# A change to a kernel

A Trainium2 kernel in raw Bass. Each change is traced through the code before it is run; then its result is given, and at the end why.

## The inputs

From the reference program:

~~~python
kernel_name = 'mk_seq_preln_d1_jaxref_r8_b95a69'
~~~

The reference program's inputs, by name, type and shape:

~~~text
L0_attn_x: float32 [4, 512, 128]
L0_attn_ln_g: float32 [128]
L0_attn_ln_b: float32 [128]
L0_attn_W_in: float32 [128, 512]
L0_attn_conv_w: float32 [256, 4]
L0_attn_conv_b: float32 [256]
L0_attn_W_xp: float32 [256, 40]
L0_attn_W_dt: float32 [8, 256]
L0_attn_b_dt: float32 [256]
L0_attn_A_log: float32 [256, 16]
L0_attn_D_param: float32 [256]
L0_attn_W_out: float32 [256, 128]
L0_attn_res_scale: float32 [1]
L0_ffn_t_emb: float32 [4, 128]
L0_ffn_sw1: float32 [128, 256]
L0_ffn_sb1: float32 [256]
L0_ffn_sw3: float32 [128, 256]
L0_ffn_sb3: float32 [256]
L0_ffn_sw2: float32 [256, 128]
L0_ffn_sb2: float32 [128]
L0_ffn_w1: float32 [8, 128, 128]
L0_ffn_b1: float32 [8, 128]
L0_ffn_w2: float32 [8, 128, 128]
L0_ffn_b2: float32 [8, 128]
~~~

## The kernel

This version passes the check below. Parts that the changes do not touch are left out, as marked.

~~~python
import concourse.bass as bass
from concourse import mybir
from contextlib import ExitStack
SEQS, T, D = 4, 512, 128
E, N, R, TAPS = 256, 16, 8, 4
HALF = 2
CH = T // 128
EXPERTS, CLASS = 8, T // 8
HID = 256
VECS = 2 + 5 * HALF + EXPERTS
VECS1 = 2 + 2 * HALF
EPS = 1e-5
KEEP = T + TAPS - 1
PAIRS = N // 2
WARM = 10
# ... lines 16 to 59 stand in the diff
    "POOL": [("fac2", 3), ("x1b", 3)],
    "SP": [("store", 2), ("store", 3)],
}
SPARE = ("g0", "g1", "eu0", "eu1", "fo")
TAKES = {"u0a": ["u0"], "u1a": ["u1"], "fo0": ["fo"],
# ... lines 65 to 70 stand in the diff
        yield ("unit", u)
# ... lines 72 to 80 stand in the diff
             if item[0] in steps and (item[0] != "tr1" or item[1] in VIA_RING) for name in steps[item[0]]]
    names = [(name, b) for name, b in names if b < SEQS - 1 or name not in spare]
    return {name: u for u, name in enumerate(names)}
# ... lines 84 to 88 left out
def build(nc, x, ln_g, ln_b, W_in, conv_w, conv_b, W_xp, W_dt, b_dt, A_log, D_param, W_out, res_scale,
# ... lines 90 to 94 left out
    with ExitStack() as ctx:
        def sb(name, shape, dt=f32):
            return ctx.enter_context(nc.sbuf_tensor(name, shape, dt))
        def ps(name, shape):
            return ctx.enter_context(nc.psum_tensor(name, shape, f32))
        def sem(name):
            return ctx.enter_context(nc.semaphore(name))
        ident = sb("ident", [128, 128])
        vec_rows, vec_rows2 = sb("vec_rows", [VECS1, 128]), sb("vec_rows2", [VECS - VECS1, 128])
        cols = sb("cols", [128, VECS])
        g_col, b_col = cols[:, 0:1], cols[:, 1:2]
        cb_col, dtb_col, d_col, sb1_col, sb3_col = (cols[:, 2 + 2 * i:4 + 2 * i] for i in range(5))
# ... lines 107 to 112 left out
        a_log, a_exp, a_neg = sb("a_log", [128, HALF, N]), sb("a_exp", [128, HALF, N]), sb("a_neg", [128, HALF, N])
        w_out = sb("w_out", [128, HALF, D])
        rs_col = sb("rs_col", [128, 1])
# ... lines 116 to 123 stand in the diff
        mv1, mv2 = sb("mv1", [128, SEQS, CH, 2]), sb("mv2", [128, SEQS, CH, 2])
        both, inv1, scale_r, shift_r, inv2 = (
            sb(n, [128, SEQS, CH]) for n in ("both", "inv1", "scale_r", "shift_r", "inv2"))
        shift2, k_eps = sb("shift2", [128, SEQS, CH]), sb("k_eps", [128, SEQS, CH])
# ... lines 128 to 139 stand in the diff
        x1, x1b = sb("x1", [128, CH, D]), sb("x1b", [128, CH, D])
        xn2, xT = sb("xn2", [128, CH, D]), sb("xT", [128, T])
        hs1 = sb("hs1", [128, HALF, T])
        he = sb("he", [128, EXPERTS, 2 * CLASS])
        xn = [hs1[:, b].rearrange("p (c d) -> p c d", c=CH) for b in range(2)]
        xn += [he[:, CH * b:CH * b + CH] for b in range(2)]
        fo = hs1[:, 0]
        res = sb("res", [128, 2, CH, D])
        yacc = ps("yacc", [128, T])
        h = ps("h", [128, 2, T])
        decay = [ps(f"decay{i}", [128, T]) for i in range(DECAYS)]
        bank = [ps(f"bank{i}", [128, T]) for i in range(BANKS)]
        spare = {"g0": h[:, 0], "g1": h[:, 1], "eu0": decay[0], "eu1": decay[1], "fo": decay[2]}
        x_in = [sem(f"x_in{b}") for b in range(SEQS)]
        in_vecs, in_vecs2, in_w_in, in_w_mid, in_w_scan, in_w_ffn = (
# ... lines 155 to 170 stand in the diff
            sem(n) for n in ("decay_ok", "drive_ok", "scan_ok", "hc_ok", "hcp_ok", "yacc_ok"))
        yd_ok, yg_ok, x1_ok, x1b_ok, xn2_ok, xT_ok = (sem(n) for n in ("yd_ok", "yg_ok", "x1_ok", "x1b_ok", "xn2_ok", "xT_ok"))
# ... lines 173 to 215 stand in the diff
            return b, hf, p
        block = ctx.enter_context(nc.Block())
        @block.sync
# ... lines 219 to 225 stand in the diff
                                 conv_w.rearrange("e k -> (e k)").partition_broadcast(128)).then_inc(in_w_in, 16)
            for i, vec in enumerate((D_param, sb1, sb3, b1)):
                src = vec if len(vec.shape) == 2 else vec.rearrange("(h p) -> h p", p=128)
                sp.dma_start(vec_rows2[2 * i:2 * i + src.shape[0], :], src).then_inc(in_vecs2, 16)
            sp.dma_start(bias_rows[0:EXPERTS, :], b2).then_inc(in_w_ffn, 16)
            sp.dma_start(bias_rows[EXPERTS:EXPERTS + 1, :], sb2.rearrange("(o d) -> o d", o=1)).then_inc(in_w_ffn, 16)
            sp.dma_start(route_sb[:, :, :], route).then_inc(in_w_ffn, 16)
            sp.dma_start(w_out[:, :, :], W_out.rearrange("(h p) d -> p h d", p=128)).then_inc(in_w_ffn, 16)
            sp.dma_start(w_s1[:, :], sw1).then_inc(in_w_ffn, 16)
            sp.dma_start(w_s3[:, :], sw3).then_inc(in_w_ffn, 16)
            sp.dma_start(w_s2[:, :, :], sw2.rearrange("(h p) d -> p h d", p=128)).then_inc(in_w_ffn, 16)
            sp.dma_start(w_e1[:, :, :], w1.rearrange("e c h -> c e h")).then_inc(in_w_ffn, 16)
            sp.dma_start(w_e2, w2.rearrange("e h c -> h e c")).then_inc(in_w_ffn, 16)
            sp.dma_start(rs_col[:, :], res_scale.partition_broadcast(128)).then_inc(in_w_ffn, 16)
            def load_bc(b, p):
# ... lines 241 to 247 stand in the diff
            for item in order("SP"):
                if item[0] == "unit":
                    b, hf, p = parts(item[1])
                    if hf == 1 and b < SEQS - 1:
                        load_bc(b + 1, p)
                if item[0] == "bc_out":
                    b = item[1]
                    sp.wait_ge(small_ok, b + 1)
                    sp.dma_start(bc_scratch[b].rearrange("n k t -> (n k) t"), small[0:ROW_DT, b % 2, :]).then_inc(bc_out, 16)
                    sp.wait_ge(bc_out, 16 * (b + 1))
# ... lines 258 to 260 left out
                if item[0] == "store":
                    b = item[1]
                    sp.wait_ge(res_ok, b + 1)
# ... lines 264 to 266 left out
            for i in range(2):
                sp.wait_ge(stored[i], 32 * (SEQS // 2))
        @block.gpsimd
        def _(pool):
            chain, tt = [0], nc.gpsimd.tensor_tensor
            def link(ins):
                chain[0] += 1
                ins.then_inc(pool_chain, 1)
                pool.wait_ge(pool_chain, chain[0])
            pool.dma_start(xp_in[:, :, :], W_xp.rearrange("(h p) r -> p h r", p=128)).then_inc(in_w_mid, 16)
            pool.dma_start(w_dt[ROW_DT:ROWS, :], W_dt).then_inc(in_w_mid, 16)
            pool.dma_start(a_log[:, :, :], A_log.rearrange("(h p) n -> p h n", p=128)).then_inc(in_w_scan, 16)
# ... lines 279 to 285 stand in the diff
                                    pattern=[[-1, 128]], channel_multiplier=1).then_inc(const_ok, 1)
            nc.gpsimd.memset(xnT[:, :, 0:TAPS - 1], 0.0).then_inc(pad_ok, 1)
            def unit(g):
                b, hf, p = parts(g)
                if p == 0:
                    pool.wait_ge(wdt_ok, 2 * b + hf + 1)
                if hf == 0:
                    pool.wait_ge(bcbc_in[p], 16 * (b + 1))
# ... lines 294 to 307 stand in the diff
                if s == "unit":
                    g = item[1]
                    if g == 0:
# ... lines 311 to 317 stand in the diff
                    if g >= 1 and on_pool(g - 1):
                        c_multiply(g - 1)
                    if g + LEAD < UNITS:
                        unit(g + LEAD)
                elif s == "fac1":
                    seqs = slice(0, 1) if b == 0 else slice(1, SEQS)
                    pool.wait_ge(var1_ok, 2 * seqs.stop)
                    tt(out=both[:, seqs, :], in0=both[:, seqs, :], in1=k_mhalf[:, seqs, :], op=ALU.pow).then_inc(fac1_ok, 1)
                elif s == "facr":
                    link(tt(out=inv1[:, :, :], in0=inv1[:, :, :], in1=k_mhalf[:, :, :], op=ALU.pow))
# ... lines 328 to 335 stand in the diff
                    pool.wait_ge(mv2_ok, CH * (b + 1))
                    link(tt(out=inv2[:, b, :], in0=mv2[:, b, :, 1], in1=k_eps[:, b, :], op=ALU.add))
                    link(tt(out=inv2[:, b, :], in0=inv2[:, b, :], in1=k_mhalf[:, b, :], op=ALU.pow))
                    link(tt(out=shift2[:, b, :], in0=inv2[:, b, :], in1=mv2[:, b, :, 0], op=ALU.mult))
                    tt(out=shift2[:, b, :], in0=shift2[:, b, :], in1=k_mone[:, b, :], op=ALU.mult).then_inc(fac2_ok, 1)
                elif s == "x1b":
                    if b == 0:
# ... lines 343 to 349 stand in the diff
            for i, vec in enumerate((ln_g, ln_b, conv_b, b_dt)):
                row = i if i < 2 else 2 * i - 2
                src = vec.rearrange("(h p) -> h p", p=128)
                act.dma_start(vec_rows[row:row + src.shape[0], :], src).then_inc(in_vecs, 16)
            def full(step, b):
                act.wait_ge(filled, FILLED[step, b] + 1)
                if (step, b) not in USES:
                    return spare[step], None
                u = USES[step, b]
                return bank[u % BANKS], u % BANKS
# ... lines 360 to 367 stand in the diff
                n = 2 * p + k
                if p == 0:
# ... lines 370 to 376 stand in the diff
                    act.wait_ge(yd_ok, 2 * (b - 1))
                fn(u2[:, b % 2, hf], m[:, :], ACT.Silu, bias=cb_col[:, hf:hf + 1]).then_inc(u2_ok, 1)
                act.wait_ge(u2_ok, 2 * b + hf + 1)
                act.sem_inc(freed[k], 1)
            def silu_z(hf, b):
# ... lines 382 to 389 stand in the diff
                    g = item[1]
                    if g == 0:
                        act.wait_ge(aneg_ok, 1)
                        for r in range(DECAYS):
                            decay_row(r)
# ... lines 395 to 404 stand in the diff
                elif s == "gelu":
                    nc.scalar.preload_act_table_set("gelu_and_others")
                elif s == "cols":
                    m, k = full(s, b)
                    fn(cols[:, 0:VECS1], m[:, 0:VECS1], ACT.Identity).then_inc(cols_ok, 1)
                    act.wait_ge(cols_ok, 1)
                    act.sem_inc(freed[k], 1)
# ... lines 412 to 430 stand in the diff
                    act.wait_ge(facr_ok, 1)
                    act.wait_ge(xn_ok, b + 1)
                    for c in range(CH):
                        fn(xin[:, b, c, :], xin[:, b, c, :], ACT.Identity, scale=scale_r[:, b, c:c + 1],
# ... lines 435 to 471 stand in the diff
                        act.wait_ge(xT_ok, b)
                    for c in range(CH):
                        fn(xn2[:, c, :], x1[:, c, :], ACT.Identity, scale=inv2[:, b, c:c + 1],
                           bias=shift2[:, b, c:c + 1]).then_inc(xn2_ok, 1)
                elif s == "tr2":
                    m, k = full(s, b)
                    fn(xT[:, :], m[:, :], ACT.Identity).then_inc(xT_ok, 1)
# ... lines 479 to 492 stand in the diff
                            e = 4 * part + i
# ... lines 494 to 500 stand in the diff
                    m, k = full(s, b)
                    fn(fo[:, :], m[:, :], ACT.Identity).then_inc(fo_ok, 1)
                    act.wait_ge(fo_ok, b + 1)
                    free(k)
        @block.tensor
# ... lines 506 to 512 stand in the diff
                u = USES[step, b]
                if u >= BANKS:
                    pe.wait_ge(freed[u % BANKS], u // BANKS)
                return bank[u % BANKS]
            def taken(step, b):
                return bank[USES[step, b] % BANKS] if (step, b) in USES else spare[step]
# ... lines 519 to 525 stand in the diff
                    pe.wait_ge(yd_ok, 2 * b + hf)
# ... lines 527 to 542 stand in the diff
                        mm(yacc[:, 0:128], ident[:, :], ident[:, :], start=True, stop=True)
                elif s == "cols":
                    pe.wait_ge(in_vecs, 16 * 4)
                    nc.tensor.transpose(take(s, b)[:, 0:VECS1], vec_rows[:, :], ident[0:VECS1, 0:VECS1]).then_inc(filled, 1)
                elif s == "cols2":
                    pe.wait_ge(in_vecs2, 16 * 4)
                    rows = VECS - VECS1
                    nc.tensor.transpose(take(s, b)[:, 0:rows], vec_rows2[:, :], ident[0:rows, 0:rows]).then_inc(filled, 1)
# ... lines 551 to 559 stand in the diff
                    for c in range(CH):
                        ins = nc.tensor.transpose(m[:, c * 128:(c + 1) * 128], xn[b][:, c, :], ident[:, :])
                    ins.then_inc(filled if b in VIA_RING else early_ok, 1)
                elif s in ("u0a", "u0b", "u1a", "u1b"):
                    hf = int(s[1])
                    m = take(s[:2], b) if s[2] == "a" else taken(s[:2], b)
                    if s == "u0a":
                        if b == 0:
                            pe.wait_ge(pad_ok, 1)
                        pe.wait_ge(xnT_ok, b + 1)
                    for k in ((0, 1) if s[2] == "a" else (2, 3)):
                        if b == 0 and hf == 0:
                            pe.wait_ge(conv_ok, k + 1)
                        ins = mm(m[:, :], w_conv[:, k, hf * 128:(hf + 1) * 128], xnT[:, b, k:k + T],
                                 start=(k == 0), stop=(k == TAPS - 1))
                    if s[2] == "b":
                        ins.then_inc(filled, 1)
# ... lines 577 to 581 left out
                elif s == "xd":
# ... lines 583 to 586 left out
                    for hf in range(HALF):
                        ins = mm(m[0:ROWS, :], w_xp[:, hf, :], u2[:, b % 2, hf], start=(hf == 0), stop=(hf == 1))
# ... lines 589 to 595 left out
                elif s == "wo":
                    m = take(s, b)
                    pe.wait_ge(yg_ok, 2 * (b + 1))
                    for c in range(CH):
                        for hf in range(HALF):
                            ins = mm(m[:, c * D:(c + 1) * D], yg[:, hf, c * 128:(c + 1) * 128], w_out[:, hf, :],
                                     start=(hf == 0), stop=(hf == 1))
                    ins.then_inc(filled, 1)
                elif s == "tr2":
                    m = take(s, b)
                    pe.wait_ge(xn2_ok, CH * (b + 1))
                    for c in range(CH):
                        ins = nc.tensor.transpose(m[:, c * 128:(c + 1) * 128], xn2[:, c, :], ident[:, :])
# ... lines 609 to 615 left out
                elif s in ("eu0", "eu1"):
                    m = take(s, b)
                    for i in range(4):
                        e = 4 * int(s[2]) + i
                        ins = mm(m[:, i * 128:(i + 1) * 128].rearrange("p (k i) -> p k i", k=2), w_e1[:, e, :],
# ... lines 621 to 627 left out
                elif s in ("fo1", "fo2"):
# ... lines 629 to 633 left out
                    for e in range(4 * part - 4, 4 * part):
                        ins = mm(by_class(m[:, :])[:, classes_of(e), :], w_e2h[:, e, :],
# ... lines 636 to 638 left out
                elif s == "bt":
                    m = take(s, b)
                    pe.wait_ge(fo_ok, b + 1)
                    for c in range(CH):
                        ins = nc.tensor.transpose(m[:, c * 128:(c + 1) * 128], fo[:, c * 128:(c + 1) * 128], ident[:, :])
                    ins.then_inc(filled, 1)
        @block.vector
        def _(dve):
            v = nc.vector
            def full(step, b):
                dve.wait_ge(filled, FILLED[step, b] + 1)
                if (step, b) not in USES:
                    return spare[step], None
                u = USES[step, b]
                return bank[u % BANKS], u % BANKS
            def free(k):
                if k is not None:
                    dve.sem_inc(freed[k], 1)
            def stats(src, stat, mv, stat_ok, mv_ok, b):
                for c in range(CH):
                    v.bn_stats(out=stat[:, b, c, :], in_=src[:, c, :]).then_inc(stat_ok, 1)
                for c in range(CH):
                    dve.wait_ge(stat_ok, CH * b + c + 1)
                    v.bn_aggr(out=mv[:, b, c, :], in_=stat[:, b, c, :]).then_inc(mv_ok, 1)
                dve.wait_ge(mv_ok, CH * (b + 1))
            for item in order("DVE"):
                s, b = item[0], item[1]
# ... lines 666 to 674 stand in the diff
                        dve.wait_ge(decay_ok, r + 1)
                        if g == 0:
                            dve.wait_ge(drive_ok, k + 1)
                        v.tensor_tensor_scan((h_sb if on_pool(g) else h)[:, k], decay[r % DECAYS][:, :], drive[:, g % DRIVES, k], 0.0,
                                             ALU.mult, ALU.add).then_inc(scan_ok, 1)
                    if on_pool(g):
                        continue
# ... lines 682 to 695 stand in the diff
                    stats(xin[:, b], stat1, mv1, stat1_ok, mv1_ok, b)
                    v.tensor_scalar(both[:, b, :], mv1[:, b, :, 1], 1.0 + EPS, EPS * EPS, ALU.mult, ALU.add).then_inc(var1_ok, 1)
                    v.tensor_scalar(inv1[:, b, :], mv1[:, b, :, 1], EPS, None, ALU.add).then_inc(var1_ok, 1)
                elif s == "w_conv":
                    dve.wait_ge(in_w_in, 32)
                    for k in range(TAPS):
                        v.tensor_tensor(out=w_conv[:, k, :], in0=w_in[:, 0:E], in1=taps[:, :, k],
                                        op=ALU.mult).then_inc(conv_ok, 1)
                elif s == "w_xp":
                    dve.wait_ge(in_w_mid, 32)
                    for hf in range(HALF):
                        rows = w_xp[:, hf, 0:ROW_DT].rearrange("p (n k) -> p n k", k=2)
                        v.tensor_copy(rows[:, :, 0], xp_in[:, hf, R:R + N]).then_inc(xpw_ok, 1)
                        v.tensor_copy(rows[:, :, 1], xp_in[:, hf, R + N:R + 2 * N]).then_inc(xpw_ok, 1)
                        v.tensor_copy(w_xp[:, hf, ROW_DT:ROWS], xp_in[:, hf, 0:R]).then_inc(xpw_ok, 1)
                elif s == "a_neg":
# ... lines 712 to 717 stand in the diff
                    dve.sem_inc(freed[k], 1)
                elif s == "xn":
                    dve.wait_ge(fac1_ok, min(b, 1) + 1)
                    for c in range(CH):
                        ins = v.tensor_scalar(xn[b][:, c, :], xin[:, b, c, :], mv1[:, b, c, 0:1], both[:, b, c:c + 1],
                                              ALU.subtract, ALU.mult)
                    ins.then_inc(xn_ok, 1)
# ... lines 725 to 733 stand in the diff
                        dve.wait_ge(xT_ok, b)
                    for c in range(CH):
                        v.tensor_scalar(xn2[:, c, :], x1[:, c, :], mv2[:, b, c, 0:1], inv2[:, b, c:c + 1],
# ... lines 737 to 752 stand in the diff
                    dve.wait_ge(yacc_ok, PAIRS * (q + 1))
                    if b == 0:
# ... lines 755 to 764 stand in the diff
                elif s == "wo":
                    m, k = full(s, b)
                    dve.wait_ge(xres_ok, CH * (b + 1))
                    if b >= 1:
                        dve.wait_ge(xn2_ok, CH * b)
                        dve.wait_ge(x1b_ok, b)
                    v.scalar_tensor_tensor(out=x1[:, :, :].rearrange("p c d -> p (c d)"), in0=m[:, :], scalar=rs_col[:, :],
                                           in1=xin[:, b].rearrange("p c d -> p (c d)"),
                                           op0=ALU.mult, op1=ALU.add).then_inc(x1_ok, 1)
                    dve.wait_ge(x1_ok, b + 1)
                    dve.sem_inc(freed[k], 1)
                elif s == "ln2":
                    stats(x1, stat2, mv2, stat2_ok, mv2_ok, b)
                elif s in ("g0", "g1"):
# ... lines 779 to 781 left out
                    v.scalar_tensor_tensor(out=hs1[:, hf], in0=m[:, :], scalar=sb3_col[:, hf:hf + 1], in1=hs1[:, hf],
                                           op0=ALU.add, op1=ALU.mult).then_inc(hs_ok, 1)
# ... lines 784 to 799 left out
def kernel(**inputs):
# ... lines 801 to 811 left out
    for j in range(8):
        at = slice(64 * (j % 2), 64 * (j % 2) + 64)
# ... lines 814 to 822 left out
~~~

## The check

Each version is built for the chip and then run in the instruction-level simulator with its race detector on. The run must end, and the outputs must be finite and agree with the reference within bounds. A version can fail by a data race, a semaphore race, a deadlock, NaN or inf, wrong values, a read of memory that it has not written, or a refusal by the build. The simulator fills memory that was never written with NaN and refuses most reads of bytes that still belong to an earlier tile.

## Change 1, to the kernel above

~~~diff
--- before.py
+++ after.py
@@ -16,44 +16,43 @@
 UNITS = SEQS * N
 DECAYS, DRIVES, HCS, BANKS = 3, 3, 3, 2
 LEAD = 2
-ON_POOL = (2, 6)
+ON_POOL = (1, 5)
 VIA_RING = (0, 2, 3)
 ROW_DT, ROWS = 2 * N, 2 * N + R
 FIRST = {
     "PE": [("warm", 0), ("cols", 0), ("tr1", 0), ("u0a", 0), ("u0b", 0), ("u1a", 0), ("u1b", 0), ("xd", 0),
-           ("tr1", 1), ("dt0", 0), ("dt1", 0), ("u0a", 1)],
-    "ACT": [("cols", 0), ("tr1", 0), ("a_exp", 0), ("u0", 0), ("u1", 0), ("log_exp", 0), ("xd", 0), ("relu0", 0),
-            ("exp0", 0), ("ln0", 0)],
+           ("tr1", 1), ("dt0", 0)],
+    "ACT": [("cols", 0), ("tr1", 0), ("a_exp", 0), ("u0", 0), ("u1", 0), ("soft", 0), ("xd", 0), ("sp0", 0), ("exp", 0)],
     "DVE": [("ln1", 0), ("xn", 0), ("w_conv", 0), ("w_xp", 0), ("ln1", 1), ("ln1", 2), ("ln1", 3), ("a_neg", 0),
-            ("xn", 1), ("xn", 2), ("xn", 3), ("tr1", 1), ("soft", 0)],
+            ("xn", 1), ("xn", 2), ("xn", 3), ("tr1", 1), ("wdt0", 0)],
     "POOL": [("fac1", 0), ("fac1", 1), ("facr", 0)],
     "SP": [("bc_out", 0)],
 }
 EARLY = {
-    "PE": {3: [("z0", 0), ("z1", 0)], 4: [("cols2", 0)], 5: [("tr1", 2)], 8: [("tr1", 3)], 10: [("bias", 0)]},
+    "PE": {0: [("dt1", 0)], 5: [("cols2", 0)], 6: [("tr1", 2)], 8: [("tr1", 3)], 10: [("bias", 0)],
+           11: [("z0", 0), ("z1", 0)]},
     "DVE": {5: [("cols2", 0)], 11: [("bias", 0)]},
-    "ACT": {1: [("xres", 0)], 2: [("xres", 1)], 6: [("tr1", 2)], 9: [("tr1", 3)], 12: [("xres", 2)], 13: [("xres", 3)]},
-    "POOL": {}, "SP": {},
+    "ACT": {1: [("sp1", 0)], 6: [("tr1", 2)], 8: [("tr1", 3), ("xres", 0)], 10: [("xres", 1)], 11: [("z", 0)],
+            13: [("xres", 2)], 14: [("xres", 3)]},
+    "POOL": {2: [("wdt1", 0)], 13: [("gate0", 0)]}, "SP": {},
 }
 PROJ = {
-    "PE": {-1: ["u0a"], 0: ["u0b"], 1: ["u1a"], 2: ["u1b"], 3: ["z0", "z1"], 5: ["xd"], 6: ["dt0"], 14: ["dt1"]},
-    "ACT": {3: ["uz"], 5: ["xd"], 7: ["relu0"], 8: ["exp0", "ln0"], 9: ["one0"], 15: ["relu1"], 16: ["exp1", "ln1"],
-            17: ["one1"]},
+    "PE": {0: ["u0a"], 1: ["u0b"], 2: ["u1a"], 3: ["u1b"], 4: ["xd"], 7: ["z0", "z1"], 9: ["dt0", "dt1"]},
+    "ACT": {3: ["u"], 4: ["xd"], 7: ["z"], 9: ["sp"]},
     "DVE": {},
-    "POOL": {10: ["cor0"], 11: ["sum0"], 12: ["dt0"], 13: ["wdt0"], 18: ["cor1"], 19: ["sum1"], 20: ["dt1"], 21: ["wdt1"]},
-    "SP": {7: ["bc_out"]},
+    "POOL": {10: ["wdt0"], 12: ["wdt1"]},
+    "SP": {5: ["bc_out"]},
 }
-PROJ_0 = {"ACT": {16: ["relu1", "exp1", "ln1"], 17: ["one1"]}, "POOL": PROJ["POOL"], "PE": {}, "DVE": {}, "SP": {}}
 FFN = {
-    "PE": {4: ["wo"], 8: ["tr2"], 9: ["s0", "s1"], 10: ["g0"], 11: ["g1"], 12: ["eu0", "eu1"], 13: ["fo0"],
-           14: ["fo1", "fo2"], 20: ["bt"]},
-    "ACT": {7: ["xn2"], 8: ["tr2"], 9: ["s"], 13: ["eu"], 15: ["fo"]},
-    "DVE": {-8: ["y0"], 0: ["y1"], 5: ["wo", "ln2"], 11: ["g0"], 12: ["g1"], 21: ["bt"]},
-    "POOL": {-7: ["gate0"], 1: ["gate1"], 6: ["fac2"], 9: ["x1b"]},
+    "PE": {5: ["wo"], 9: ["tr2"], 11: ["s0", "s1"], 12: ["g0", "g1"], 13: ["eu0", "eu1"], 14: ["fo0"],
+           15: ["fo1", "fo2"], 20: ["bt"]},
+    "ACT": {7: ["xn2"], 9: ["tr2"], 11: ["s"], 13: ["eu"], 15: ["fo"]},
+    "DVE": {-8: ["y0"], 0: ["y1"], 5: ["wo", "ln2"], 12: ["g0", "g1"], 21: ["bt"]},
+    "POOL": {-7: ["gate0"], 1: ["gate1"], 6: ["fac2"], 8: ["x1b"]},
     "SP": {21: ["store"]},
 }
 LAST = {
-    "PE": [("acc", 3), ("bt", 2), ("wo", 3), ("tr2", 3), ("s0", 3), ("s1", 3), ("eu0", 3), ("eu1", 3), ("g0", 3),
+    "PE": [("acc", 3), ("bt", 2), ("wo", 3), ("hot", 24), ("tr2", 3), ("s0", 3), ("s1", 3), ("eu0", 3), ("eu1", 3), ("g0", 3),
            ("g1", 3), ("fo0", 3), ("fo1", 3), ("fo2", 3), ("bt", 3)],
     "ACT": [("silu", 3), ("tr2", 3), ("s", 3), ("gelu", 3), ("eu", 3), ("fo", 3), ("store", 3)],
     "DVE": [("y1", 3), ("gate1", 3), ("wo", 3), ("ln2", 3), ("bt", 2), ("xn2", 3), ("g0", 3), ("g1", 3), ("bt", 3)],
@@ -65,6 +64,15 @@
          **{s: [s] for s in ("cols", "cols2", "bias", "tr1", "z0", "z1", "xd", "dt0", "dt1", "wo", "tr2", "s0", "s1", "g0",
                              "g1", "eu0", "eu1", "bt")}}
 FILLS = {"u0b": ["u0"], "u1b": ["u1"], "fo2": ["fo"], **{s: v for s, v in TAKES.items() if s not in ("u0a", "u1a", "fo0")}}
+def on_pool(g):
+    return g % PAIRS in ON_POOL
+def multiplied(g):
+    return sum(on_pool(i) == on_pool(g) for i in range(g + 1))
+def added_after(g):
+    if on_pool(g):
+        return []
+    return [g, g - 1] if g % PAIRS and on_pool(g - 1) else [g]
+TURN = {g: i for i, g in enumerate(a for g in range(UNITS) for a in added_after(g))}
 def order(engine):
     yield from FIRST[engine]
     for u in range(UNITS):
@@ -72,9 +80,9 @@
         yield from EARLY[engine].get(u, [])
         for c in range(SEQS):
             at = u - N * (c - 1)
-            yield from ((s, c) for s in (PROJ if c else PROJ_0)[engine].get(at, []) if at >= 0 or c > 1)
+            yield from ((s, c) for s in PROJ[engine].get(at, []) if c >= 1)
         for c in range(SEQS):
-            yield from ((s, c) for s in FFN[engine].get(u - N * (c + 1), []))
+            yield from ((s, c) for s in FFN[engine].get(u - N * (c + 1), []) if (s, c) != ("gate0", 0))
     yield from LAST[engine]
 def numbers(steps, spare=()):
     names = [(name, item[1]) for item in order("PE")
@@ -116,8 +124,8 @@
         w_s1, w_s3, w_s2 = sb("w_s1", [128, HID]), sb("w_s3", [128, HID]), sb("w_s2", [128, HALF, D])
         w_e1, w_e2h = sb("w_e1", [128, EXPERTS, 128]), sb("w_e2h", [128, EXPERTS, 128])
         bias_rows, route_sb = sb("bias_rows", [EXPERTS + 1, D]), sb("route_sb", [EXPERTS + 1, CH, 128])
-        bias_tok = sb("bias_tok", [128, CH, D])
-        minus_one = sb("minus_one", [128, 1])
+        route_i = sb("route_i", [EXPERTS + 1, CLASS // 4, 8])
+        bias_tok = sb("bias_tok", [128, D])
         k_mhalf, k_one, k_mone = (sb(n, [128, SEQS, CH]) for n in ("k_mhalf", "k_one", "k_mone"))
         xin = sb("xin", [128, SEQS, CH, D])
         stat1, stat2 = sb("stat1", [128, SEQS, CH, 6]), sb("stat2", [128, SEQS, CH, 6])
@@ -128,12 +136,11 @@
         xnT = sb("xnT", [128, SEQS, KEEP])
         u2, gz = sb("u2", [128, 2, HALF, T]), sb("gz", [128, 2, HALF, T])
         small = sb("small", [ROWS, 2, T])
-        bexp, brelu, bln, bcor = (sb(n, [128, T]) for n in ("bexp", "brelu", "bln", "bcor"))
-        dt, wdt = sb("dt", [128, HALF, T]), sb("wdt", [128, HALF, T])
+        dt, wdt = sb("dt", [128, 2, HALF, T]), sb("wdt", [128, 2, HALF, T])
         bcbc = sb("bcbc", [128, N, 2, T])
         drive = sb("drive", [128, DRIVES, 2, T])
         hc = sb("hc", [128, HCS, 2, T])
-        h_sb = sb("h_sb", [128, 2, T])
+        h_sb, hcp = (sb(n, [128, 2, T]) for n in ("h_sb", "hcp")) if ON_POOL else (None, None)
         yd, yg = sb("yd", [128, HALF, T]), sb("yg", [128, HALF, T])
         taps = yd[:, :, :].rearrange("p h t -> p (h t)").rearrange("p (e k) -> p e k", k=TAPS)
         w_e2 = yg[:, :, :].rearrange("p h t -> p (h t)").rearrange("p (e c) -> p e c", e=EXPERTS)
@@ -155,16 +162,15 @@
             sem(n) for n in ("in_vecs", "in_vecs2", "in_w_in", "in_w_mid", "in_w_scan", "in_w_ffn"))
         const_ok, pad_ok, conv_ok, xpw_ok = (sem(n) for n in ("const_ok", "pad_ok", "conv_ok", "xpw_ok"))
         a_ok, aneg_ok, e2h_ok, bias_ok, cols_ok = (sem(n) for n in ("a_ok", "aneg_ok", "e2h_ok", "bias_ok", "cols_ok"))
-        cols2_ok, early_ok = sem("cols2_ok"), sem("early_ok")
-        stat1_ok, mv1_ok, fac1_ok, facr_ok, stat2_ok, mv2_ok, fac2_ok, var1_ok, one_ok = (
-            sem(n) for n in ("stat1_ok", "mv1_ok", "fac1_ok", "facr_ok", "stat2_ok", "mv2_ok", "fac2_ok", "var1_ok",
-                             "one_ok"))
+        cols2_ok, early_ok, route_ok = sem("cols2_ok"), sem("early_ok"), sem("route_ok")
+        stat1_ok, mv1_ok, fac1_ok, facr_ok, stat2_ok, mv2_ok, fac2_ok, var1_ok = (
+            sem(n) for n in ("stat1_ok", "mv1_ok", "fac1_ok", "facr_ok", "stat2_ok", "mv2_ok", "fac2_ok", "var1_ok"))
         pool_chain = sem("pool_chain")
         xn_ok, xres_ok, xnT_ok, u2_ok = (sem(n) for n in ("xn_ok", "xres_ok", "xnT_ok", "u2_ok"))
         small_ok, bc_out = sem("small_ok"), sem("bc_out")
         bcbc_in = [sem(f"bcbc_in{i}") for i in range(PAIRS)]
-        babs_ok, brelu_ok, bexp_ok, bln_ok = (sem(n) for n in ("babs_ok", "brelu_ok", "bexp_ok", "bln_ok"))
-        bcor_ok, bcor2_ok, bsum_ok, dt_ok, wdt_ok = (sem(n) for n in ("bcor_ok", "bcor2_ok", "bsum_ok", "dt_ok", "wdt_ok"))
+        dt_ok, wdt_ok = sem("dt_ok"), sem("wdt_ok")
+        gz_ok = [sem(f"gz_ok{i}") for i in range(2)]
         filled = sem("filled")
         freed = [sem(f"freed{i}") for i in range(BANKS)]
         decay_ok, drive_ok, scan_ok, hc_ok, hcp_ok, yacc_ok = (
@@ -173,43 +179,28 @@
         hs1_ok, hs_ok, he_ok, fo_ok, res_ok = (sem(n) for n in ("hs1_ok", "hs_ok", "he_ok", "fo_ok", "res_ok"))
         stored = [sem(f"stored{i}") for i in range(2)]
         def tokens(v):
-            return v.rearrange("(i c jj) d -> jj i c d", c=CH, jj=2)
-        def softplus_end(eng, on, s, b, hf):
-            q = 2 * b + hf
-            if s == "cor":
-                eng.wait_ge(one_ok, q)
-                on.tensor_tensor(out=bcor[:, :], in0=bexp[:, :], in1=bcor[:, :], op=ALU.subtract).then_inc(bcor2_ok, 1)
-            elif s == "sum":
-                eng.wait_ge(bcor2_ok, q + 1)
-                eng.wait_ge(brelu_ok, q + 1)
-                on.tensor_tensor(out=brelu[:, :], in0=brelu[:, :], in1=bcor[:, :], op=ALU.add).then_inc(bsum_ok, 1)
-            elif s == "dt":
-                eng.wait_ge(bln_ok, q + 1)
-                eng.wait_ge(bsum_ok, q + 1)
-                if q >= 2:
-                    eng.wait_ge(decay_ok, N * (q - 1))
-                on.tensor_tensor(out=dt[:, hf], in0=bln[:, :], in1=brelu[:, :], op=ALU.add).then_inc(dt_ok, 1)
-            else:
-                eng.wait_ge(dt_ok, q + 1)
-                eng.wait_ge(u2_ok, 2 * (b + 1))
-                on.tensor_tensor(out=wdt[:, hf], in0=dt[:, hf], in1=u2[:, b % 2, hf], op=ALU.mult).then_inc(wdt_ok, 1)
+            return v.rearrange("(c p) d -> p c d", c=CH)
+        def weigh(eng, on, b, hf):
+            eng.wait_ge(dt_ok, 2 * b + hf + 1)
+            eng.wait_ge(u2_ok, 2 * (b + 1))
+            if b >= 2:
+                eng.wait_ge(scan_ok, 2 * (N * (b - 2) + PAIRS * (hf + 1)))
+            on.tensor_tensor(out=wdt[:, b % 2, hf], in0=dt[:, b % 2, hf], in1=u2[:, b % 2, hf], op=ALU.mult).then_inc(wdt_ok, 1)
         def gate(eng, on, b, hf):
             eng.wait_ge(yd_ok, 2 * b + hf + 1)
+            eng.wait_ge(gz_ok[b % 2], 2 * (b // 2) + hf + 1)
             if b == 0:
                 eng.wait_ge(e2h_ok, 1)
             if b >= 1:
                 eng.wait_ge(x1_ok, b)
             on.tensor_tensor(out=yg[:, hf, :], in0=yd[:, hf, :], in1=gz[:, b % 2, hf], op=ALU.mult).then_inc(yg_ok, 1)
         def store(eng, b, jj):
-            eng.dma_start(tokens(out[b])[jj], res[64 * jj:64 * jj + 64, b % 2]).then_inc(stored[b % 2], 16)
+            at = slice(64 * jj, 64 * jj + 64)
+            eng.dma_start(tokens(out[b])[at], res[at, b % 2]).then_inc(stored[b % 2], 16)
         def drives(g):
             return g + 2
-        def on_pool(g):
-            return g % PAIRS in ON_POOL
-        def multiplied(g):
-            return sum(on_pool(i) == on_pool(g) for i in range(g + 1))
-        def wait_hc(eng, g):
-            eng.wait_ge(hcp_ok if on_pool(g) else hc_ok, multiplied(g))
+        def product(g):
+            return hcp if on_pool(g) else hc[:, (multiplied(g) - 1) % HCS]
         def parts(g):
             b, n = divmod(g, N)
             hf, p = divmod(n, PAIRS)
@@ -219,7 +210,7 @@
         def _(sp):
             for b in range(SEQS):
                 for jj in range(2):
-                    sp.dma_start(xin[64 * jj:64 * jj + 64, b], tokens(x[b])[jj]).then_inc(x_in[b], 16)
+                    sp.dma_start(xin[64 * jj:64 * jj + 64, b], tokens(x[b])[64 * jj:64 * jj + 64]).then_inc(x_in[b], 16)
                 if b == 0:
                     sp.dma_start(w_in[:, :], W_in).then_inc(in_w_in, 16)
                     sp.dma_start(taps.rearrange("p e k -> p (e k)"),
@@ -241,7 +232,7 @@
                 if b >= 1:
                     g = N * (b - 1) + PAIRS + p
                     sp.wait_ge(drive_ok, drives(g))
-                    wait_hc(sp, g)
+                    sp.wait_ge(hcp_ok if on_pool(g) else hc_ok, multiplied(g))
                 sp.dma_start(bcbc[:, 2 * p:2 * p + 2].rearrange("p n k t -> p (n k t)"),
                              bc_scratch[b, 2 * p:2 * p + 2].rearrange("n k t -> (n k t)").partition_broadcast(128))\
                   .then_inc(bcbc_in[p], 16)
@@ -279,7 +270,6 @@
             nc.gpsimd.memset(k_mhalf[:, :, :], -0.5)
             nc.gpsimd.memset(k_one[:, :, :], 1.0)
             nc.gpsimd.memset(k_mone[:, :, :], -1.0)
-            nc.gpsimd.memset(minus_one[:, :], -1.0)
             nc.gpsimd.memset(k_eps[:, :, :], EPS)
             link(nc.gpsimd.memset(ident[:, :], 0.0))
             nc.gpsimd.affine_select(out=ident[:, :], in_=ident[:, :], compare_op=ALU.not_equal, fill=1.0, base=0,
@@ -294,14 +284,15 @@
                 if g >= DRIVES:
                     pool.wait_ge(scan_ok, 2 * (g - DRIVES + 1))
                 nc.gpsimd.tensor_tensor(out=drive[:, g % DRIVES],
-                                        in0=wdt[:, hf].unsqueeze(1).broadcast_to([128, 2, T]),
+                                        in0=wdt[:, b % 2, hf].unsqueeze(1).broadcast_to([128, 2, T]),
                                         in1=bcbc[:, 2 * p:2 * p + 2, 0, :], op=ALU.mult).then_inc(drive_ok, 1)
             def c_multiply(g):
                 p = parts(g)[2]
                 pool.wait_ge(scan_ok, 2 * (g + 1))
-                if g >= HCS:
-                    pool.wait_ge(yacc_ok, g - HCS + 1)
-                nc.gpsimd.tensor_tensor(out=hc[:, g % HCS], in0=h_sb[:, :, :], in1=bcbc[:, 2 * p:2 * p + 2, 1, :],
+                if multiplied(g) > 1:
+                    before = max(i for i in range(g) if on_pool(i))
+                    pool.wait_ge(yacc_ok, TURN[before] + 1)
+                nc.gpsimd.tensor_tensor(out=hcp[:, :, :], in0=h_sb[:, :, :], in1=bcbc[:, 2 * p:2 * p + 2, 1, :],
                                         op=ALU.mult).then_inc(hcp_ok, 1)
             for item in order("POOL"):
                 s, b = item[0], item[1]
@@ -311,7 +302,7 @@
                         pool.wait_ge(bcbc_in[0], 16)
                         pool.wait_ge(wdt_ok, 1)
                         for k in range(2):
-                            nc.gpsimd.tensor_tensor(out=drive[:, 0, k], in0=wdt[:, 0], in1=bcbc[:, k, 0, :],
+                            nc.gpsimd.tensor_tensor(out=drive[:, 0, k], in0=wdt[:, 0, 0], in1=bcbc[:, k, 0, :],
                                                     op=ALU.mult).then_inc(drive_ok, 1)
                         for ahead in range(1, LEAD):
                             unit(ahead)
@@ -328,8 +319,8 @@
                     tt(out=scale_r[:, :, :], in0=inv1[:, :, :], in1=k_one[:, :, :], op=ALU.add)
                     link(tt(out=shift_r[:, :, :], in0=inv1[:, :, :], in1=mv1[:, :, :, 0], op=ALU.mult))
                     tt(out=shift_r[:, :, :], in0=shift_r[:, :, :], in1=k_mone[:, :, :], op=ALU.mult).then_inc(facr_ok, 1)
-                elif s in ("cor0", "cor1", "sum0", "sum1", "dt0", "dt1", "wdt0", "wdt1"):
-                    softplus_end(pool, nc.gpsimd, s[:-1], b, int(s[-1]))
+                elif s in ("wdt0", "wdt1"):
+                    weigh(pool, nc.gpsimd, b, int(s[-1]))
                 elif s in ("gate0", "gate1"):
                     gate(pool, nc.gpsimd, b, int(s[-1]))
                 elif s == "fac2":
@@ -343,7 +334,7 @@
                         pool.wait_ge(bias_ok, 1)
                     if b >= 1:
                         pool.wait_ge(res_ok, b)
-                    tt(out=x1b[:, :, :], in0=x1[:, :, :], in1=bias_tok[:, :, :], op=ALU.add).then_inc(x1b_ok, 1)
+                    tt(out=x1b[:, :, :], in0=x1[:, :, :], in1=bias_tok[:, :].unsqueeze(1).broadcast_to([128, CH, D]), op=ALU.add).then_inc(x1b_ok, 1)
         @block.scalar
         def _(act):
             fn = nc.scalar.activation
@@ -360,8 +351,8 @@
             def free(k):
                 if k is not None:
                     act.sem_inc(freed[k], 1)
-            def log_exp():
-                nc.scalar.preload_act_table_set("natural_log_exp_and_others")
+            def exp_set():
+                nc.scalar.preload_act_table_set("exp_and_others")
             def decay_row(r):
                 g, k = divmod(r, 2)
                 b, hf, p = parts(g)
@@ -370,7 +361,7 @@
                     act.wait_ge(dt_ok, 2 * b + hf + 1)
                 if r >= DECAYS:
                     act.wait_ge(scan_ok, r - DECAYS + 1)
-                fn(decay[r % DECAYS][:, :], dt[:, hf, :], ACT.Exp, scale=a_neg[:, hf, n:n + 1]).then_inc(decay_ok, 1)
+                fn(decay[r % DECAYS][:, :], dt[:, b % 2, hf, :], ACT.Exp, scale=a_neg[:, hf, n:n + 1]).then_inc(decay_ok, 1)
             def silu_u(hf, b):
                 m, k = full(f"u{hf}", b)
                 if b >= 2:
@@ -382,8 +373,18 @@
                 m, k = full(f"z{hf}", b)
                 if b >= 2:
                     act.wait_ge(yg_ok, 2 * (b - 1))
-                fn(gz[:, b % 2, hf].rearrange("p (j i) -> p j i", j=8),
-                   m[:, :].rearrange("p (i j) -> p j i", j=8), ACT.Silu).then_inc(freed[k], 1)
+                fn(gz[:, b % 2, hf], m[:, :], ACT.Silu).then_inc(gz_ok[b % 2], 1)
+                act.wait_ge(gz_ok[b % 2], 2 * (b // 2) + hf + 1)
+                act.sem_inc(freed[k], 1)
+            def softplus(hf, b):
+                m, k = full(f"dt{hf}", b)
+                fn(dt[:, b % 2, hf], m[:, :], ACT.Softplus, bias=dtb_col[:, hf:hf + 1]).then_inc(dt_ok, 1)
+                act.wait_ge(dt_ok, 2 * b + hf + 1)
+                act.sem_inc(freed[k], 1)
+            def silu_set():
+                nc.scalar.preload_act_table_set("silu_and_others")
+            def softplus_set():
+                nc.scalar.preload_act_table_set("softplus")
             for item in order("ACT"):
                 s, b = item[0], item[1]
                 if s == "unit":
@@ -395,10 +396,12 @@
                     for r in range(2 * g + DECAYS, 2 * g + 2 + DECAYS):
                         if r < 2 * UNITS:
                             decay_row(r)
-                elif s == "log_exp":
-                    log_exp()
+                elif s == "exp":
+                    exp_set()
+                elif s == "soft":
+                    softplus_set()
                 elif s == "silu":
-                    nc.scalar.preload_act_table_set("silu_and_others")
+                    silu_set()
                 elif s == "store":
                     act.wait_ge(res_ok, b + 1)
                     store(act, b, 1)
@@ -412,19 +415,11 @@
                 elif s == "a_exp":
                     act.wait_ge(in_w_scan, 16)
                     fn(a_exp[:, :, :], a_log[:, :, :], ACT.Exp).then_inc(a_ok, 1)
-                elif s in ("one0", "one1"):
-                    q = 2 * b + int(s[-1])
-                    act.wait_ge(bsum_ok, q)
-                    fn(bcor[:, :], bexp[:, :], ACT.Identity, bias=1.0).then_inc(bcor_ok, 1)
-                    act.wait_ge(bcor_ok, q + 1)
-                    fn(bcor[:, :], bcor[:, :], ACT.Identity, bias=minus_one[:, :]).then_inc(one_ok, 1)
                 elif s == "tr1":
                     m, k = full("tr1", b)
                     if b > 0:
                         act.wait_ge(xnT_ok, b)
-                    fn(xnT[:, b, TAPS - 1:].rearrange("p (i j) -> p j i", j=8),
-                       m[:, :].rearrange("p (j i) -> p j i", j=8), ACT.Identity,
-                       scale=g_col, bias=b_col).then_inc(xnT_ok, 1)
+                    fn(xnT[:, b, TAPS - 1:], m[:, :], ACT.Identity, scale=g_col, bias=b_col).then_inc(xnT_ok, 1)
                     act.wait_ge(xnT_ok, b + 1)
                     act.sem_inc(freed[k], 1)
                 elif s == "xres":
@@ -435,37 +430,29 @@
                            bias=shift_r[:, b, c:c + 1]).then_inc(xres_ok, 1)
                 elif s in ("u0", "u1"):
                     silu_u(int(s[1]), b)
-                elif s == "uz":
+                elif s == "u":
+                    silu_set()
                     for hf in range(HALF):
                         silu_u(hf, b)
-                    for c in ((0, 1) if b == 1 else (b,)):
-                        for hf in range(HALF):
-                            silu_z(hf, c)
-                    log_exp()
+                    exp_set()
+                elif s == "z":
+                    silu_set()
+                    for hf in range(HALF):
+                        silu_z(hf, b)
+                    exp_set()
+                elif s == "sp0":
+                    softplus(0, b)
+                elif s in ("sp1", "sp"):
+                    softplus_set()
+                    for hf in range(HALF):
+                        if s == "sp" or hf == 1:
+                            softplus(hf, b)
+                    exp_set()
                 elif s == "xd":
                     m, k = full(s, b)
                     fn(small[:, b % 2], m[0:ROWS, :], ACT.Identity).then_inc(small_ok, 1)
                     act.wait_ge(small_ok, b + 1)
                     act.sem_inc(freed[k], 1)
-                elif s in ("relu0", "relu1"):
-                    hf = int(s[-1])
-                    q = 2 * b + hf
-                    m, k = full(f"dt{hf}", b)
-                    if q >= 1:
-                        act.wait_ge(bcor2_ok, q)
-                        act.wait_ge(dt_ok, q)
-                    fn(bexp[:, :], m[:, :], ACT.Abs, bias=dtb_col[:, hf:hf + 1]).then_inc(babs_ok, 1)
-                    fn(brelu[:, :], m[:, :], ACT.Relu, bias=dtb_col[:, hf:hf + 1]).then_inc(brelu_ok, 1)
-                    act.wait_ge(brelu_ok, q + 1)
-                    act.sem_inc(freed[k], 1)
-                elif s in ("exp0", "exp1"):
-                    q = 2 * b + int(s[-1])
-                    act.wait_ge(babs_ok, q + 1)
-                    fn(bexp[:, :], bexp[:, :], ACT.Exp, scale=-1.0).then_inc(bexp_ok, 1)
-                elif s in ("ln0", "ln1"):
-                    q = 2 * b + int(s[-1])
-                    act.wait_ge(bexp_ok, q + 1)
-                    fn(bln[:, :], bexp[:, :], ACT.Ln, bias=1.0).then_inc(bln_ok, 1)
                 elif s == "xn2":
                     act.wait_ge(fac2_ok, b + 1)
                     if b >= 1:
@@ -479,14 +466,18 @@
                     act.wait_ge(xT_ok, b + 1)
                     act.sem_inc(freed[k], 1)
                 elif s == "s":
+                    if b < SEQS - 1:
+                        silu_set()
                     for hf in range(HALF):
                         m, k = full(f"s{hf}", b)
                         fn(hs1[:, hf], m[:, :], ACT.Silu, bias=sb1_col[:, hf:hf + 1]).then_inc(hs1_ok, 1)
                         if hf == 1 and b < SEQS - 1:
-                            log_exp()
+                            exp_set()
                         act.wait_ge(hs1_ok, 2 * b + hf + 1)
                         act.sem_inc(freed[k], 1)
                 elif s == "eu":
+                    if b < SEQS - 1:
+                        nc.scalar.preload_act_table_set("gelu_and_others")
                     for part in range(2):
                         m, k = full(f"eu{part}", b)
                         for i in range(4):
@@ -494,7 +485,7 @@
                             ins = fn(he[:, e, :], m[:, i * 128:(i + 1) * 128], ACT.Gelu, bias=b1_col[:, e:e + 1])
                         ins.then_inc(he_ok, 1)
                         if part == 1 and b < SEQS - 1:
-                            log_exp()
+                            exp_set()
                         act.wait_ge(he_ok, 2 * b + part + 1)
                         free(k)
                 elif s == "fo":
@@ -506,7 +497,7 @@
         def _(pe):
             mm = nc.tensor.matmul
             def by_class(v):
-                return v.rearrange("p (j i) -> p j i", j=8)
+                return v.rearrange("p (i j) -> p j i", j=8)
             def take(step, b):
                 if (step, b) not in USES:
                     return spare[step]
@@ -519,7 +510,7 @@
             def accumulate(g):
                 b, hf, p = parts(g)
                 if g < UNITS - 1:
-                    wait_hc(pe, g)
+                    pe.wait_ge(hcp_ok if on_pool(g) else hc_ok, multiplied(g))
                 if g == 0:
                     pe.wait_ge(xnT_ok, 2)
                 elif p == 0:
@@ -527,16 +518,21 @@
                 for k in range(2):
                     if g == UNITS - 1:
                         pe.wait_ge(hc_ok, multiplied(g) + k)
-                    ins = mm(yacc[:, :], ident[:, :], hc[:, g % HCS, k], start=(p == 0 and k == 0),
-                             stop=(p == PAIRS - 1 and k == 1))
+                    ins = mm(yacc[:, :], ident[:, :], product(g)[:, k], start=(p == 0 and k == 0),
+                             stop=(TURN[g] % PAIRS == PAIRS - 1 and k == 1))
                 ins.then_inc(yacc_ok, 1)
             for item in order("PE"):
                 s, b = item[0], item[1]
                 if s == "unit":
                     if item[1] >= 1:
-                        accumulate(item[1] - 1)
+                        for g in added_after(item[1] - 1):
+                            accumulate(g)
                 elif s == "acc":
-                    accumulate(UNITS - 1)
+                    for g in added_after(UNITS - 1):
+                        accumulate(g)
+                elif s == "hot":
+                    for i in range(b):
+                        mm(yacc[:, 0:128], ident[:, :], ident[:, :], start=True, stop=True)
                 elif s == "warm":
                     pe.wait_ge(const_ok, 1)
                     for i in range(WARM):
@@ -551,9 +547,9 @@
                 elif s == "bias":
                     pe.wait_ge(in_w_ffn, 16 * 10)
                     m = take(s, b)
-                    for c in range(CH):
-                        ins = mm(m[:, c * D:(c + 1) * D], route_sb[:, c, :], bias_rows[:, :], start=True, stop=True)
-                    ins.then_inc(filled, 1)
+                    pe.wait_ge(route_ok, 1)
+                    mm(m[:, 0:D], route_i[:, :, :].rearrange("e i j -> e (i j)"), bias_rows[:, :],
+                       start=True, stop=True).then_inc(filled, 1)
                 elif s == "tr1":
                     m = take(s, b) if b in VIA_RING else yacc
                     pe.wait_ge(xn_ok, b + 1)
@@ -666,9 +662,9 @@
                 if s == "unit":
                     g = item[1]
                     b, hf, p = parts(g)
+                    if multiplied(g) > 1:
+                        dve.wait_ge(hcp_ok if on_pool(g) else hc_ok, multiplied(g) - 1)
                     if g > 0:
-                        if multiplied(g) > 1:
-                            dve.wait_ge(hcp_ok if on_pool(g) else hc_ok, multiplied(g) - 1)
                         dve.wait_ge(drive_ok, drives(g))
                     for k in range(2):
                         r = 2 * g + k
@@ -682,14 +678,15 @@
                     dve.wait_ge(scan_ok, 2 * g + 2)
                     if hf == 0:
                         dve.wait_ge(bcbc_in[p], 16 * (b + 1))
-                    if g >= HCS:
-                        dve.wait_ge(yacc_ok, g - HCS + 1)
+                    if multiplied(g) > HCS:
+                        before = max(i for i in range(g) if not on_pool(i) and multiplied(i) == multiplied(g) - HCS)
+                        dve.wait_ge(yacc_ok, TURN[before] + 1)
                     if g == UNITS - 1:
                         for k in range(2):
-                            v.tensor_tensor(out=hc[:, g % HCS, k], in0=h[:, k], in1=bcbc[:, 2 * p + k, 1, :],
+                            v.tensor_tensor(out=product(g)[:, k], in0=h[:, k], in1=bcbc[:, 2 * p + k, 1, :],
                                             op=ALU.mult).then_inc(hc_ok, 1)
                     else:
-                        v.tensor_tensor(out=hc[:, g % HCS], in0=h[:, :, :], in1=bcbc[:, 2 * p:2 * p + 2, 1, :],
+                        v.tensor_tensor(out=product(g), in0=h[:, :, :], in1=bcbc[:, 2 * p:2 * p + 2, 1, :],
                                         op=ALU.mult).then_inc(hc_ok, 1)
                 elif s == "ln1":
                     dve.wait_ge(x_in[b], 32)
@@ -712,6 +709,10 @@
                     dve.wait_ge(a_ok, 1)
                     v.tensor_scalar(a_neg[:, :, :], a_exp[:, :, :], -1.0, None, ALU.mult).then_inc(aneg_ok, 1)
                 elif s == "cols2":
+                    dve.wait_ge(in_w_ffn, 16 * 10)
+                    v.tensor_copy(route_i[:, :, :],
+                                  route_sb[:, :, :].rearrange("e c (jj i) -> e i (c jj)", jj=2)[:, 0:CLASS // 4, :])\
+                     .then_inc(route_ok, 1)
                     m, k = full(s, b)
                     v.tensor_copy(cols[:, VECS1:VECS], m[:, 0:VECS - VECS1]).then_inc(cols2_ok, 1)
                     dve.wait_ge(cols2_ok, 1)
@@ -725,9 +726,7 @@
                 elif s == "tr1":
                     dve.wait_ge(cols_ok, 1)
                     dve.wait_ge(early_ok, b)
-                    v.tensor_scalar(xnT[:, b, TAPS - 1:].rearrange("p (i j) -> p j i", j=8),
-                                    yacc[:, :].rearrange("p (j i) -> p j i", j=8), g_col, b_col,
-                                    ALU.mult, ALU.add).then_inc(xnT_ok, 1)
+                    v.tensor_scalar(xnT[:, b, TAPS - 1:], yacc[:, :], g_col, b_col, ALU.mult, ALU.add).then_inc(xnT_ok, 1)
                 elif s == "xn2":
                     dve.wait_ge(fac2_ok, b + 1)
                     if b >= 1:
@@ -737,16 +736,12 @@
                                         ALU.subtract, ALU.mult).then_inc(xn2_ok, 1)
                 elif s == "bias":
                     m, k = full(s, b)
-                    v.tensor_copy(bias_tok[:, :, :].rearrange("p c d -> p (c d)"), m[:, :]).then_inc(bias_ok, 1)
+                    v.tensor_copy(bias_tok[:, :], m[:, 0:D]).then_inc(bias_ok, 1)
                     dve.wait_ge(bias_ok, 1)
                     dve.sem_inc(freed[k], 1)
                     v.tensor_scalar(w_e2h[:, :, :], w_e2, 0.5, None, ALU.mult).then_inc(e2h_ok, 1)
-                elif s == "soft":
-                    dve.wait_ge(bexp_ok, 1)
-                    v.tensor_scalar(bcor[:, :], bexp[:, :], 1.0, 1.0, ALU.add, ALU.subtract).then_inc(bcor_ok, 1)
-                    dve.wait_ge(bcor_ok, 1)
-                    for step in ("cor", "sum", "dt", "wdt"):
-                        softplus_end(dve, v, step, 0, 0)
+                elif s == "wdt0":
+                    weigh(dve, v, b, 0)
                 elif s in ("y0", "y1"):
                     hf = int(s[-1])
                     q = 2 * b + hf
@@ -755,10 +750,7 @@
                         dve.wait_ge(cols2_ok, 1)
                     if q >= 2:
                         dve.wait_ge(yg_ok, q - 1)
-                    v.scalar_tensor_tensor(out=yd[:, hf].rearrange("p (j i) -> p j i", j=8),
-                                           in0=u2[:, b % 2, hf].rearrange("p (i j) -> p j i", j=8),
-                                           scalar=d_col[:, hf:hf + 1],
-                                           in1=yacc[:, :].rearrange("p (i j) -> p j i", j=8),
+                    v.scalar_tensor_tensor(out=yd[:, hf], in0=u2[:, b % 2, hf], scalar=d_col[:, hf:hf + 1], in1=yacc[:, :],
                                            op0=ALU.mult, op1=ALU.add).then_inc(yd_ok, 1)
                 elif s == "gate1":
                     gate(dve, v, b, 1)
~~~

### Trace

1. Inventory, in diff order.
 - Constants and schedule: `ON_POOL` (1, 5); `PROJ_0` gone; z, dt, tr1 and FFN steps moved; `("hot", 24)` added.
 - `on_pool` and `multiplied` move out of `build`; new `added_after`, `TURN`; `order` drops sequence 0 from PROJ and `("gate0", 0)` from FFN.
 - SBUF: `route_i` added; `bias_tok` one chunk; `minus_one`, `bexp`, `brelu`, `bln`, `bcor` gone; `dt`, `wdt` doubled; `hcp` added.
 - Semaphores: softplus set removed; `gz_ok[2]`, `route_ok` added.
 - `tokens` becomes `(c p) d -> p c d`; `weigh` replaces `softplus_end`; gate waits on `gz_ok`; `product(g)` picks hcp or an hc slot.
 - ACT: `Softplus` directly, explicit table sets, no permutations. PE: natural-order `by_class`, reordered accumulation, one bias matmul. DVE: new hc waits, `route_i` copy, plain y step.

2. Token order. Partition p, chunk c now holds token 128c+p. A chunk transpose lands it at column 128c+p, so `xnT` in natural order is right for `xnT[:, b, k:k + T]`. z, u2 and yacc are natural too, so gate and y need no permutation. `wo` and `bt` cut 128-column chunks, again (c, p). `by_class` now sends t = 8i+j to class j, the same t mod 8 as before. Load and store take `[at]`, shape [64, 4, 128], equal to `res[at, b % 2]`.

3. Bias. Previously partition 64jj+i of chunk c was token 8i+2c+jj. Now class = p mod 8 in every chunk, since 128 is a multiple of 8. `route_i[e, i, 2c+jj] = route_sb[e, c, 64jj+i]`, i < CLASS // 4 = 16, gives [9, 16, 8], or 128 columns with class p mod 8. c and jj have steps 128 and 64, so they merge. DVE copies after `in_w_ffn` 160 (ten DMAs); PE waits `route_ok` 1. x1b broadcasts `bias_tok` over c after `bias_ok`. Values agree.

4. Accumulation order. Units 0..7 give `added_after`: [0], [], [2,1], [3], [4], [], [6,5], [7]. PE order is 0,2,1,3,4,6,5,7. Start falls on 0, stop on TURN 7, and each half still makes eight `yacc_ok` increments, matching `PAIRS * (q + 1)`. Unit 63 is p=7, with 62 not on Pool, so only [63]. `multiplied(63)` is 48; 47 earlier increments plus two give 48 and 49, as PE waits with k.

5. Slot reuse. DVE unit 4 is its fourth product, slot 0; before=0, wait 1. Unit 6 takes slot 1, before=2, TURN 1, wait 2. Unit 7: before=3, wait 4. Unit 11: before=7, wait 8; this includes unit 5's Pool product, made at Pool unit 6, so no cycle. Unit 10: before=6, TURN 5, wait 6. Pool unit 5 rewrites hcp after yacc_ok 3, when unit 1 (TURN 2) is read. For h_sb, DVE unit 5 waits hcp_ok 1.

6. Do `dt` and `wdt` slots race? For b=2, `weigh` waits scan_ok 2*(0+8(hf+1)): every drive of that half of b-2 was consumed. `softplus` at b=2 (ACT unit 25) has no wait on the weigh readers. ACT has by then waited scan_ok well past 34, however; those scans waited `drive_ok`, and the drives waited `wdt_ok`. Its own decay reads of that slot are likewise confirmed through scan_ok. The order holds transitively.

7. gz. z(1) runs at ACT 7 before z(0) at 11; separate parity semaphores make counts exact. z(2) at 23 waits yg_ok 2 (gate1(0), Pool 17); z(3) at 39 waits 4 (gate1(1), Pool 33). gate0(0) at Pool 13 needs e2h_ok (DVE 11) and gz_ok[0] (ACT 11), both available.

8. Bank ring at startup. Uses: cols 0, tr1 1, u0 2, u1 3, xd 4, dt0 5, dt1 6, u0(1) 7, u1(1) 8, xd(1) 9, cols2 10, tr1(2) 11, z0(1) 12, z1(1) 13, tr1(3) 14, dt0(1) 15, dt1(1) 16, bias 17, z0(0) 18, z1(0) 19. Each needs the use two before freed. Use 8 (PE 2) needs dt1, freed at ACT 1. Use 12 (PE 7) needs cols2, DVE 5. Use 14 (PE 8) needs z0(1), ACT 7. Use 16 needs tr1(3), ACT 8. Use 19 (PE 11) needs bias, DVE 11, whose unit needs decay rows 22 and 23 from ACT 9 and 10. No circle.

9. Middle period: u0 at 0, u1 at 2, xd and the old bt at 4, wo 5, z0/z1 7, dt0/dt1/tr2 9, s 11, g 12, eu 13, fo 14-15. ACT takes u at 3, xd 4, z 7, sp then tr2 9, s 11, eu 13, fo 15; DVE takes bt then wo at 5 (older sequence first), g at 12. On each engine consumption follows fill order. DVE unit v needs ACT only through unit v-1's decay rows, so an ACT step at v waiting on PE v leaves DVE v-1 free. wo(0) at 21 follows gate1(0) at Pool 17.

10. Weights timing: wdt1(0) at Pool 2 precedes unit(8), called at Pool 6; wdt0(1) at 10 precedes unit(16), called at 14. The first `wdt_ok` increment is DVE's, and Pool waited for it before its own. x1b(1) at Pool 40 waits res_ok 1 from bt(0), DVE 37.

11. `hot` writes yacc 24 times. Was y1(3) still reading? PE passed `yg_ok` 8 in wo(3), which follows yd_ok 8, so the reads are over. Nobody reads yacc afterwards.

12. Space. Change: -1536 (bias_tok) -8192 (four scratch rows) +8192 (dt, wdt) +4096 (hcp) +512 (route_i), minus the small minus_one: about +3 KiB. Printed and inferred tensors come to about 207,620 bytes against about 212,800 usable. Some declarations are left out, so this is an estimate, but it leaves about 5 KiB. PSUM stays at 1+2+3+2 = 8 banks. There are fewer semaphores.

13. Tables. Silu, Softplus, Exp and Gelu each follow their preload, and `exp_set()` returns before decay rows. `sp0` runs after `soft`, with only an Identity between. The Trainium skill's ScalarE page lists sets by name without a complete list, so whether `"softplus"` is a valid set name is not decided there. `dtb_col` lies in columns 4:6, inside VECS1=6, written before use.

14. Weighing. No printed line gives a race, cycle or wrong value. The riskiest new access is the hcp rewrite, closed by `pool.wait_ge(yacc_ok, TURN[before] + 1)`. The remaining doubts are the Softplus table name and unseen lines. The forecast is a pass.

Verdict before the run: it passes the check (chance of passing: 80 in 100).

### Result

The version passed the check. It also gave the right result on a Trainium2 chip.

## Why change 1 passed

A near version failed with a data race:

~~~text
RaceCondition: Single-core race (core 0)
READ(gz) without proper synchronization with prior op WRITE(gz) which is Activation instruction #57, but this READ is only synchronized with Activation instructions through #55.
Prior Instruction I-655 : ACT Activation wait:S[filled]>=19 out=[dt.float32@gz_set:[[2048, 128], [1, 512]]] in=[dt.float32@bank0_set:[[512, 128], [1, 512]], 0, 1, 0] func=ActivationFunctionType.Silu  update:S[freed0]++1
Current Instruction I-265 :  PL TensorTensor wait:S[e2h_ok]>=1 out=[dt.float32@yg_set:[[1024, 128], [1, 512]]] in=[dt.float32@yd_set:[[1024, 128], [1, 512]], dt.float32@gz_set:[[2048, 128], [1, 512]]] op=AluOpType.mult  update:S[yg_ok]++1
~~~

From that version to this one:

~~~diff
--- before.py
+++ after.py
@@ -171,4 +171,5 @@
         bcbc_in = [sem(f"bcbc_in{i}") for i in range(PAIRS)]
         dt_ok, wdt_ok = sem("dt_ok"), sem("wdt_ok")
+        gz_ok = [sem(f"gz_ok{i}") for i in range(2)]
         filled = sem("filled")
         freed = [sem(f"freed{i}") for i in range(BANKS)]
@@ -188,4 +189,5 @@
         def gate(eng, on, b, hf):
             eng.wait_ge(yd_ok, 2 * b + hf + 1)
+            eng.wait_ge(gz_ok[b % 2], 2 * (b // 2) + hf + 1)
             if b == 0:
                 eng.wait_ge(e2h_ok, 1)
@@ -372,5 +374,7 @@
                 if b >= 2:
                     act.wait_ge(yg_ok, 2 * (b - 1))
-                fn(gz[:, b % 2, hf], m[:, :], ACT.Silu).then_inc(freed[k], 1)
+                fn(gz[:, b % 2, hf], m[:, :], ACT.Silu).then_inc(gz_ok[b % 2], 1)
+                act.wait_ge(gz_ok[b % 2], 2 * (b // 2) + hf + 1)
+                act.sem_inc(freed[k], 1)
             def softplus(hf, b):
                 m, k = full(f"dt{hf}", b)
~~~

The easiest place to break is `gate` for sequence 0. Pool runs `("gate0", 0)` at unit 13, and ACT writes that half of `gz` at unit 11, after decay rows 25 and 26.

In the near version `gate` for sequence 0 waited only on `yd_ok` and `e2h_ok`; Silu's increment went to `freed[k]`, which Pool never waits on. Pool's best evidence was indirect. At unit 13, `unit(15)` waits `scan_ok` 2*(15-3+1) = 26, proving scans through row 25. Row 25, row 26 and Silu z0 are consecutive activations on ACT, with only the table preload of `silu_set()` between the last two, which fits the message: write #57, synchronized only through #55.

The kernel before the change lacked the wait too. There z for sequence 0 ran in `uz` at ACT 3, and gate0(0) at Pool 9 followed `scan_ok` 18, whose row 17 ACT issued at unit 7, after `uz`.

Now Silu increments `gz_ok[b % 2]` and gate waits `2 * (b // 2) + hf + 1`. The parity split matters: z(1) runs at ACT 7, before z(0) at ACT 11, so one shared counter would be satisfied by z(1). ACT waits for the same count before `act.sem_inc(freed[k], 1)`, so PE still gets the bank only after the read. The deciding rule, from the message and the code: a read on another engine than its writer must be ordered after that writer by a wait, direct or through other engines, that cannot be met before that writer has completed.

The trace in hindsight. The forecast was right. Step 7 decided it: z(1) before z(0), separate parity counters, and the gate wait. It did not work out how little the other Pool waits cover. Recounted slots, turns, ring uses and thresholds in steps 4, 5, 8 and 10 hold.

Step 13 is false in "Silu, Softplus, Exp and Gelu each follow their preload": `("u0", 0)` follows `("a_exp", 0)` and calls `silu_u` with no `silu_set()` between, and `("a_exp", 0)` itself runs Exp with no preload before it. The ScalarE page says the compiler back end loads the set before every activation that needs one.

Step 12's total of 207,620 rested on left-out declarations; the build settles that it fits. The run also settles the doubt over the name `"softplus"`.

To carry over. When a producer step is moved later than, or reordered against, its sequence siblings, recount which of its instructions the consumer's existing waits really cover, and check that a counter shared across sequences cannot be met by another sequence's increments.
